# A change to a kernel

A Trainium2 kernel in raw Bass. Each change is traced through the code before it is run; then its result is given, and at the end why.

## The inputs

From the reference program:

~~~python
kernel_name = 'mk_prb_d1_jaxref_r4_fc8c6e'
_drawn_inputs = setup_inputs
def setup_inputs(seed: int=0):
    np.random.seed(seed)
    _w = jnp.asarray
    def _L0_attn_setup():
        import jax, jax.numpy as jnp
        import numpy as np
        H = 16
        D_IN = 512
        D_H = D_IN // H
        key = jax.random.key(seed)
        k1, k2, k3 = jax.random.split(key, 3)
        b, L = (2, 512)
        x = jax.random.normal(k1, (b, L, D_IN), dtype=jnp.float32)
        W_qkv = jax.random.normal(k2, (3 * D_IN, D_IN), dtype=jnp.float32) * D_IN ** (-0.5)
        W_o = jax.random.normal(k3, (D_IN, D_IN), dtype=jnp.float32) * D_IN ** (-0.5)
        return {'x': x, 'W_qkv': W_qkv, 'W_o': W_o}
    _L0_attn_in = _L0_attn_setup()
    def _L0_ffn_setup():
        import jax, jax.numpy as jnp
        import numpy as np
        EPS = 1e-06
        Q_B = 128.0
        def layer_norm(x):
            mean = jnp.mean(x, axis=-1, keepdims=True)
            var = jnp.var(x, axis=-1, keepdims=True)
            return (x - mean) / jnp.sqrt(var + EPS)
        def absmax_quant(x):
            gamma = jnp.max(jnp.abs(x), axis=-1, keepdims=True)
            x_hat = jnp.clip(x * Q_B / gamma, -Q_B + EPS, Q_B - EPS)
            return x_hat * gamma / Q_B
        def ternarize_weights(w):
            gamma = jnp.mean(jnp.abs(w))
            return jnp.sign(jnp.round(w / (gamma + EPS))) * gamma
        def bitlinear(x, w):
            xn = layer_norm(x)
            x_hat = xn + jax.lax.stop_gradient(absmax_quant(xn) - xn)
            w_hat = w + jax.lax.stop_gradient(ternarize_weights(w) - w)
            return jnp.einsum('bsd,od->bso', x_hat, w_hat)
        key = jax.random.key(seed)
        k1, k2, k3 = jax.random.split(key, 3)
        B, S, D = (4, 512, 512)
        x = jax.random.normal(k1, (B, S, D), dtype=jnp.float32)
        w_fc = jax.random.normal(k2, (4 * D, D), dtype=jnp.float32) / np.sqrt(D)
        w_proj = jax.random.normal(k3, (D, 4 * D), dtype=jnp.float32) / np.sqrt(4 * D)
        return {'x': x, 'w_fc': w_fc, 'w_proj': w_proj}
    _L0_ffn_in = _L0_ffn_setup()
    _d = {'L0_attn_x': _L0_attn_in['x'], 'L0_attn_W_qkv': _L0_attn_in['W_qkv'], 'L0_attn_W_o': _L0_attn_in['W_o'], 'L0_ffn_w_fc': _L0_ffn_in['w_fc'], 'L0_ffn_w_proj': _L0_ffn_in['w_proj']}
    _x0 = _d['L0_attn_x']
    _d['L0_attn_x'] = jax.random.normal(jax.random.fold_in(jax.random.key(seed), 1), (8, 1024, 512), dtype=_x0.dtype)
    del _x0
    return _d
def setup_inputs(seed=0):
    import zlib
    import numpy as np
    out = dict(_drawn_inputs(seed))
    spreads = {}
    factors = {}
    for name, (base, spread) in spreads.items():
        noise = np.random.default_rng([zlib.crc32(name.encode()), seed]).standard_normal(out[name].shape)
        drawn = base * np.exp(spread * noise) if base else spread * noise
        out[name] = jnp.asarray(drawn.astype(out[name].dtype))
    for name, factor in factors.items():
        out[name] = (out[name] * factor).astype(out[name].dtype)
    return out
~~~

## The kernel

This version passes the check below. Parts that the changes do not touch are left out, as marked.

~~~python
from contextlib import ExitStack
import concourse.bass as bass
from concourse import mybir
F32 = mybir.dt.float32
F32R = mybir.dt.float32r
F16 = mybir.dt.float16
ALU = mybir.AluOpType
ACT = mybir.ActivationFunctionType
AX = mybir.AxisListType
P = 128
B, L, D = 8, 1024, 512
H, DH = 16, 32
F = 4 * D
E3 = 3 * D
CD = D // P
CF = F // P
# ... lines 17 to 19 left out
BANK = 512
# ... lines 21 to 24 left out
HG = 4
GROUPS = B * H // HG
KT_N = L // P
UNITS = 2 * KT_N
STACK = 3 * DH
AUG = STACK + 2
HEAD = L * DH
POOLED = 6
def lin(g, k, c=0):
    if isinstance(g, int):
        return k * g + c
    r, a, o = g
    return r * (a * k) + (o * k + c)
def shift(g, d):
    return g + d if isinstance(g, int) else (g[0], g[1], g[2] + d)
def wait(eng, sem, value):
    if not isinstance(value, int) or value > 0:
        eng.wait_ge(sem, value)
def weight_stage(nc, W_qkv, W_o, w_fc, w_proj, keep):
    n_w = F * D
    with ExitStack() as ctx:
        sb = lambda name, shape, dt=F32: ctx.enter_context(nc.sbuf_tensor(name, shape, dt))
        sem = lambda name: ctx.enter_context(nc.semaphore(name))
        wqkv = sb("wqkv_rows", [P, 12, D])
        wo = sb("wo_rows", [P, 4, D])
        wfc = sb("wfc_rows", [P, CF, D])
        wproj = sb("wproj_rows", [P, CD, F])
        t1 = sb("ternary_fc_rows", [P, CF, D], F16)
        t2 = sb("ternary_proj_rows", [P, CD, F], F16)
        id32 = keep["id32"]
        id16 = sb("id16", [P, P], F16)
        ones16 = sb("ones16", [P, P], F16)
        part = sb("per_partition", [P, 4])
        total = sb("over_partitions", [P, 4])
        thr = sb("thresholds", [P, 6])
        ps = ctx.enter_context(nc.psum_tensor("weight_psum", [P, 4, BANK], F32))
        ps16 = ctx.enter_context(nc.psum_tensor("weight_psum16", [P, 3, 2 * BANK], F16))
        psw = ctx.enter_context(nc.psum_tensor("colsum_psum", [P, BANK], F32))
        ld = {k: sem(f"loaded_{k}") for k in ("qkv", "fc", "o", "proj")}
        ident, parts, reduced, step = sem("ident"), sem("parts"), sem("reduced"), sem("vector_step")
# ... lines 65 to 73 left out
        def _(sp):
# ... lines 75 to 79 left out
        def _(pool):
            nc.gpsimd.memset(id32[:], 0.0)
            nc.gpsimd.memset(id16[:], 0.0).then_inc(ident, 1)
            pool.wait_ge(ident, 1)
            for m in (id32, id16):
                nc.gpsimd.affine_select(out=m[:], in_=m[:], compare_op=ALU.not_equal, fill=1.0, base=0,
                                        pattern=[[-1, P]], channel_multiplier=1).then_inc(ident, 1)
            for k, value in enumerate((-0.5, EPS_LN, EPS_BIT)):
                nc.gpsimd.memset(keep["powers"][:, 4 * k:4 * k + 4], value)
            nc.gpsimd.memset(ones16[:], 1.0)
            nc.gpsimd.memset(keep["ones32"][:], 1.0).then_inc(ident, 1)
            for k, op in enumerate((bass.bass_isa.ReduceOp.max, bass.bass_isa.ReduceOp.add, bass.bass_isa.ReduceOp.add)):
                pool.wait_ge(parts, k + 1)
                nc.gpsimd.partition_all_reduce(total[:, k:k + 1], part[:, k:k + 1], P, op).then_inc(reduced, 1)
        @block.vector
        def _(dve):
            count = [0]
            def link(ins):
                count[0] += 1
                ins.then_inc(step, 1)
                dve.wait_ge(step, count[0])
            dve.wait_ge(ld["qkv"], 16)
            nc.vector.tensor_reduce(part[:, 0:1], wqkv[:], axis=AX.XY, op=ALU.max,
                                    apply_absolute_value=True).then_inc(parts, 1)
# ... lines 104 to 107 left out
            def low_parts():
                for u, (c, j) in enumerate(u32):
# ... lines 110 to 113 left out
            def ternary(k, name, rows, out, thr0, gamma):
                dve.wait_ge(ld[name], 16)
                flat = rows[:].rearrange("p a b -> p (a b)")
                nc.vector.tensor_reduce(part[:, k:k + 1], rows[:], axis=AX.XY, op=ALU.add,
                                        apply_absolute_value=True).then_inc(parts, 1)
# ... lines 119 to 139 left out
        def _(pe):
            pe.wait_ge(ident, 4)
            pe.wait_ge(ld["qkv"], 16)
            for u, (c, j) in enumerate(u32):
                wait(pe, free32, u - 3)
                for r in range(4):
                    last = nc.tensor.transpose(ps[:, u % 4, r * P:(r + 1) * P],
                                               wqkv[:, 4 * j + r, c * P:(c + 1) * P], id32[:])
                last.then_inc(full32, 1)
            def unit16(u, tiles):
                wait(pe, out16, u - 2)
                for r, tile in enumerate(tiles):
                    last = nc.tensor.transpose(ps16[:, u % 3, r * P:(r + 1) * P], tile, id16[:])
                last.then_inc(full16, 1)
# ... lines 154 to 162 left out
            for c in range(CD):
                for r in range(4):
                    last = nc.tensor.transpose(ps[:, c, r * P:(r + 1) * P], wo[:, r, c * P:(c + 1) * P], id32[:])
                last.then_inc(wo_full, 1)
            pe.wait_ge(out16, 16 + CF)
            for f in range(CF):
                last = nc.tensor.matmul(psw[:], ones16[:], keep["t2T"][:, f, :], start=(f == 0), stop=(f == CF - 1))
            last.then_inc(cs_full, 1)
        @block.scalar
        def _(act):
            act.wait_ge(scaled, 1)
            for u, (c, j) in enumerate(u32):
# ... lines 175 to 184 left out
def token_stage(nc, x, qkv_dram, yx_dram, keep):
# ... lines 186 to 188 left out
    with ExitStack() as ctx:
        sb = lambda name, shape, dt=F32: ctx.enter_context(nc.sbuf_tensor(name, shape, dt))
        sem = lambda name: ctx.enter_context(nc.semaphore(name))
        xs = sb("x_rows", [P, 2, 4, D])
        x2 = sb("x_normed", [P, 4, D])
# ... lines 194 to 202 left out
        cen = sb("centred", [P, D])
# ... lines 204 to 208 left out
        psA = ctx.enter_context(nc.psum_tensor("psA", [P, 4, BANK], F32))
        psB = ctx.enter_context(nc.psum_tensor("psB", [P, 2, BANK], F32))
        psC = ctx.enter_context(nc.psum_tensor("psC", [P, 2, BANK], F32))
# ... lines 212 to 215 left out
        x2_ready, t_full, xh_ready, xl_ready = sem("x2_ready"), sem("t_full"), sem("xh_ready"), sem("xl_ready")
        a_full, g_ready, sq_ready = sem("a_full"), sem("g_ready"), sem("sq_ready")
# ... lines 218 to 235 left out
        def turn(t, k):
            return k * (t // 2) if isinstance(t, int) else t[0] * k + (t[2] // 2) * k
        def at(t):
            return t if isinstance(t, int) else t[0] * t[1] + t[2]
        @block.sync
        def _(sp):
            sp.dma_start(xs[:, 0], x_v[0]).then_inc(x_loaded[0], 16)
            def body(t, s, has_next):
                if has_next:
                    nxt = shift(t, 1)
                    wait(sp, y_stored[1 - s], turn(nxt, 16))
                    sp.dma_start(xs[:, 1 - s], x_v[at(nxt)]).then_inc(x_loaded[1 - s], 16)
# ... lines 248 to 257 left out
        def _(pool):
# ... lines 259 to 276 left out
            def body(t, s, has_next):
                if has_next:
                    norm(shift(t, 1), 1 - s)
                for j in range(1, UNITS1):
                    pool.wait_ge(g_ready, lin(t, UNITS1, j + 1))
                    if j == 1:
                        wait(pool, st_full, lin(t, 1))
# ... lines 284 to 292 left out
        def _(dve):
            def stats(t, s):
                dve.wait_ge(x_loaded[s], turn(t, 16) + 16)
                for i in range(4):
                    last = nc.vector.bn_stats(bn[:, i, :], xs[:, s, i, :])
                last.then_inc(bn_done, 1)
                dve.wait_ge(bn_done, lin(t, 1, 1))
                nc.vector.memset(sm[:, 7, 0:1], 0.0)
                for i in range(4):
                    last = nc.vector.bn_aggr(mv[:, i, :], bn[:, i, :])
                last.then_inc(mv_ready, 1)
            def normed(t, s):
                dve.wait_ge(pool_step, lin(t, PS, PS))
                dve.wait_ge(mv_ready, lin(t, 1, 1))
                wait(dve, t_full, lin(t, 4))
                for i in range(4):
                    last = nc.vector.tensor_scalar(x2[:, i, :], xs[:, s, i, :], mv[:, i, 0:1], sm[:, 6, i:i + 1],
                                                   ALU.subtract, ALU.mult)
                last.then_inc(x2_ready, 1)
# ... lines 312 to 316 left out
            def add_square(t, j):
                dve.wait_ge(sq_ready, lin(t, UNITS1, j + 1))
                if j == 1:
                    wait(dve, st_full, lin(t, 1))
# ... lines 321 to 324 left out
            def body(t, s, has_next):
                if has_next:
                    stats(shift(t, 1), 1 - s)
                wait(dve, y_full, lin(t, 4))
                for j in range(UNITS1):
                    dve.wait_ge(g_ready, lin(t, UNITS1, j + 1))
                    pair = slice(2 * j, 2 * j + 2)
                    gj = g[:, j % 4, :].rearrange("p (a b) -> p a b", a=2)
                    nc.vector.tensor_scalar(hh[:, pair, :], gj, S["inv1"], None, ALU.mult).then_inc(hh_ready, 1)
# ... lines 334 to 336 left out
                    nc.vector.scalar_tensor_tensor(hl[:, pair, :], gj, S["inv1"], hh[:, pair, :],
                                                   ALU.mult, ALU.subtract).then_inc(hl_ready, 1)
                    if j == 4 and has_next:
                        normed(shift(t, 1), 1 - s)
                add_square(t, UNITS1 - 1)
                if has_next:
                    low(shift(t, 1), 1 - s)
# ... lines 344 to 362 left out
                for i in range(4):
# ... lines 364 to 366 left out
                    else:
                        wait(dve, y_ready, lin(t, 4))
# ... lines 369 to 378 left out
        def _(act):
            def high(t, s):
                for c in range(CD):
                    act.wait_ge(t_full, lin(t, 4, c + 1))
                    nc.scalar.copy(xh[:, s, c, :], psC[:, (1 - s + c) % 2, :]).then_inc(xh_ready, 1)
            def square(t, j):
# ... lines 385 to 387 left out
                else:
                    wait(act, sq_added, lin(t, last_adds))
                nc.scalar.activation(sq[:, j % 2, :], g[:, j % 4, :], ACT.Square).then_inc(sq_ready, 1)
            def body(t, s, has_next):
                for j in range(UNITS1):
                    act.wait_ge(a_full, lin(t, UNITS1, j + 1))
# ... lines 394 to 396 left out
                    else:
                        wait(act, hl_ready, lin(t, UNITS1, j - 3))
                        wait(act, g_added, lin(t, last_adds, j - 3))
# ... lines 400 to 404 left out
                for u in range(12):
                    i, third = divmod(u, THIRDS)
                    if u == 6 and has_next:
                        high(shift(t, 1), 1 - s)
                    act.wait_ge(b_full, lin(t, 12, u + 1))
                    if third == 0:
                        wait(act, qkv_stored[i % 2], lin(t, 32, 16 * (i // 2)))
# ... lines 412 to 417 left out
        def _(pe):
            def transposes(t, s, first=False):
                pe.wait_ge(x2_ready, lin(t, 1, 1))
                for c in range(CD):
                    if c >= 2:
                        pe.wait_ge(xl_ready, lin(t, 4, c - 1))
                    elif not first:
                        wait(pe, cen_ready, lin(t, 4, c - 5))
                    for i in range(4):
                        last = nc.tensor.transpose(psC[:, (1 - s + c) % 2, i * P:(i + 1) * P],
                                                   x2[:, i, c * P:(c + 1) * P], keep["id32"][:])
                    last.then_inc(t_full, 1)
            def body(t, s, has_next):
                pe.wait_ge(xl_ready, lin(t, 4, 4))
                for j in range(UNITS1):
                    wait(pe, g_ready, lin(t, UNITS1, j - 1))
                    for b in range(2):
                        f = 2 * j + b
                        for c in range(CD):
                            w = keep["t1T"][:, c, f * P:(f + 1) * P]
                            for k, xx in enumerate((xh, xl)):
                                last = nc.tensor.matmul(psA[:, 2 * (j % 2) + b, :], w, xx[:, s, c, :],
                                                        start=(c == 0 and k == 0), stop=(c == CD - 1 and k == 1))
                    last.then_inc(a_full, 1)
                for u in range(12):
                    i, third = divmod(u, THIRDS)
                    if u == 6 and has_next:
                        transposes(shift(t, 1), 1 - s)
                    wait(pe, b_out, lin(t, 12, u - 1))
                    cols = slice(third * BANK, (third + 1) * BANK)
                    terms = [(xx, ww, c) for c in range(CD) for xx, ww in ((xh, "wh"), (xh, "wl"), (xl, "wh"))]
                    for k, (xx, ww, c) in enumerate(terms):
                        last = nc.tensor.matmul(psB[:, u % 2, :], xx[:, s, c, i * P:(i + 1) * P], keep[ww][:, c, cols],
                                                start=(k == 0), stop=(k == len(terms) - 1))
                    last.then_inc(b_full, 1)
                pe.wait_ge(g_added, lin(t, last_adds, last_adds))
                pe.wait_ge(sq_added, lin(t, last_adds, last_adds))
                if has_next:
                    pe.wait_ge(xl_ready, lin(t, 4, 8))
                else:
                    pe.wait_ge(cen_ready, lin(t, 4))
                for q, acc in enumerate((gacc, sqacc)):
                    for i in range(4):
                        for b in range(2):
                            last = nc.tensor.matmul(psC[:, (s + 4) % 2, 4 * q + i:4 * q + i + 1],
                                                    acc[:, b * BANK + i * P:b * BANK + (i + 1) * P],
                                                    keep["ones32"][:, 0:1], start=(b == 0), stop=(b == 1))
                last.then_inc(st_full, 1)
                pe.wait_ge(hl_ready, lin(t, UNITS1, UNITS1))
                for i in range(4):
                    if i == 1:
                        pe.wait_ge(st_out, lin(t, 1, 1))
                    elif i >= 2:
                        pe.wait_ge(cen_ready, lin(t, 4, i - 1))
                    for f in range(CF):
                        for k, h in enumerate((hh, hl)):
                            last = nc.tensor.matmul(psC[:, (s + 5 + i) % 2, :], h[:, f, i * P:(i + 1) * P],
                                                    keep["t2T"][:, f, :], start=(f == 0 and k == 0),
                                                    stop=(f == CF - 1 and k == 1))
# ... lines 477 to 489 stand in the diff
    blocks = qkv_dram.rearrange("t e -> (t e)").rearrange("(m h p x) -> m p h x", h=HG, p=P, x=HEAD // P)
    with ExitStack() as ctx:
        sb = lambda name, shape, dt=F32: ctx.enter_context(nc.sbuf_tensor(name, shape, dt))
        sem = lambda name: ctx.enter_context(nc.semaphore(name))
        qn = sb("q_rows", [P, HG, KT_N, DH])
        kn = sb("k_rows", [P, HG, KT_N, DH])
        v = sb("v_rows", [P, 2, HG, KT_N, DH])
        qs = sb("q_stack", [P, 2, KT_N, 3, DH])
        ks = sb("k_stack", [P, 2, KT_N, 3, DH])
        qT = sb("q_stackT", [P, 2, HG, L], F32R)
        kT = sb("k_stackT", [P, 2, HG, L], F32R)
        pr = sb("probs", [P, 8, HG, BANK])
        acc = sb("probs_sum", [P, 2, HG, BANK])
        oraw = sb("out_raw", [P, 2, BANK])
        rden = sb("inverse_denominators", [P, BANK])
        on = sb("out_normed", [P, 2, BANK])
        mx = sb("half_maxima", [P, HG, KT_N, 2])
        nm = sb("negated_maxima", [P, 2, KT_N])
        au = sb("maxima_parts", [P, 2, 2, KT_N])
        rows = sb("maxima_rows", [2 * KT_N, 2, P])
        psX = ctx.enter_context(nc.psum_tensor("scores_for_maxima", [P, 2, BANK], F32))
        psS = ctx.enter_context(nc.psum_tensor("scores", [P, 2, 2, BANK], F32))
        psO = ctx.enter_context(nc.psum_tensor("outputs", [P, BANK], F32))
        psM = ctx.enter_context(nc.psum_tensor("misc", [P, BANK], F32))
        qk_loaded, v_loaded = sem("qk_loaded"), [sem("v_loaded0"), sem("v_loaded1")]
        ones_set = sem("ones_set")
        hi_ready, lo_ready = sem("hi_ready"), sem("lo_ready")
        t_full, t_out = sem("stacks_transposed"), sem("stacksT_ready")
        x_full, max_done, aug_step = sem("max_scores_full"), sem("max_done"), sem("maxima_step")
        a_full, rows_ready = sem("maxima_transposed"), sem("maxima_rows_ready")
        aug_loaded = [sem(f"maxima_loaded{h}") for h in range(HG)]
        s_full, exp_done, pv_done = sem("scores_full"), sem("exp_done"), sem("pv_done")
        added = sem("probs_added")
        d_full, d_out, oraw_out, on_ready = sem("den_full"), sem("den_out"), sem("out_raw_ready"), sem("out_normed_ready")
        ot_stored = [sem("ot_stored0"), sem("ot_stored1")]
        block = ctx.enter_context(nc.Block())
        def slot(g):
            return g % 2 if isinstance(g, int) else g[2] % 2
        def turn(g, k):
            return k * (g // 2) if isinstance(g, int) else g[0] * k + (g[2] // 2) * k
        def at(g):
            return g if isinstance(g, int) else g[0] * g[1] + g[2]
        def groups(eng, body):
            body(-1, False, True)
            body(0, True, True)
            with eng.Fori(0, (GROUPS - 4) // 2) as m:
                body((m, 2, 1), True, True)
                body((m, 2, 2), True, True)
# ... lines 538 to 543 stand in the diff
                    if (e[0] != "D" and nxt) or (e[0] == "D" and cur and not (e[1] and first))]
        def freed(g, e):
            if e[0] == "T":
                return t_out, lin(shift(g, 1), 4 * HG, 4 * e[1] + e[2] + 1)
            if e[0] == "A":
                return rows_ready, lin(shift(g, 1), HG, e[1] + 1)
            return d_out, lin(shift(g, -e[1]), 2, e[2] + 1)
        @block.sync
        def _(sp):
            def load_block(dst, g, section):
                group = at(g)
                return sp.dma_start(dst.rearrange("p h i d -> p h (i d)"), blocks[group + (group // 4) * 8 + 4 * section])
            def load_qk(g):
                wait(sp, lo_ready, lin(g, 2 * HG))
                load_block(qn[:], g, 0).then_inc(qk_loaded, 16)
                load_block(kn[:], g, 1).then_inc(qk_loaded, 16)
            def load_maxima(g, h):
                sp.wait_ge(rows_ready, lin(g, HG, h + 1))
                sp.dma_start(qT[STACK:AUG, slot(g), h, :].bitcast(F32).rearrange("a (i c) -> a i c", c=P),
                             rows[:, h % 2, :]).then_inc(aug_loaded[h], 16)
            def store_ot(g, hf):
                sp.wait_ge(on_ready, lin(g, 2, hf + 1))
                sp.dma_start(ot_dram[at(g)][hf], on[:, hf, :]).then_inc(ot_stored[hf], 16)
            def body(g, cur, nxt):
                n = shift(g, 1)
                if nxt:
                    wait(sp, pv_done, lin(g, UNITS))
                    load_block(v[:, slot(n)], n, 2).then_inc(v_loaded[slot(n)], 16)
                for w in range(UNITS):
                    for e in misc(g, w, cur, nxt):
                        if e[0] == "A":
# ... lines 575 to 581 stand in the diff
            store_ot(GROUPS - 1, 1)
            for hf in range(2):
                sp.wait_ge(ot_stored[hf], 16 * GROUPS)
        @block.gpsimd
        def _(pool):
            nc.gpsimd.memset(qT[96:P, :, :, :].bitcast(F32), 0.0)
            nc.gpsimd.memset(kT[96:P, :, :, :].bitcast(F32), 1.0).then_inc(ones_set, 1)
            def body(g, cur, nxt):
                if not cur:
                    return
                for hf in range(2):
                    wait(pool, d_full, lin(g, 2, hf - 1))
                    for j in range(1, POOLED):
                        pool.wait_ge(exp_done, lin(g, 2 * UNITS, 2 * (8 * hf + j) + 2))
                        if j > 1:
                            pool.wait_ge(added, lin(g, 2 * (POOLED - 1), (POOLED - 1) * hf + j - 1))
                        nc.gpsimd.tensor_tensor(acc[:, hf], pr[:, 0] if j == 1 else acc[:, hf], pr[:, j],
                                                ALU.add).then_inc(added, 1)
            groups(pool, body)
        @block.scalar
        def _(act):
            def build(g, h):
                act.wait_ge(qk_loaded, lin(g, 32, 32))
                wait(act, t_full, lin(g, 4 * HG, 4 * h - 4))
                for src, dst, step in ((kn, ks, 2), (qn, qs, 1)):
                    hi = dst[:, h % 2].bitcast(F32R)[:, :, 0:step + 1:step, :]
                    nc.scalar.copy(hi, src[:, h].unsqueeze(2).to_broadcast([P, KT_N, 2, DH])).then_inc(hi_ready, 1)
            def exp(g, w, hp):
                act.wait_ge(s_full, lin(g, 2 * UNITS, 2 * w + hp + 1))
                if hp == 0:
                    j, q = w % 8, w // 8 - 1
                    wait(act, pv_done, lin(g, UNITS, w - 7))
                    if j < POOLED:
                        wait(act, added, lin(g, 2 * (POOLED - 1), (POOLED - 1) * q + max(j, 1)))
                    else:
                        wait(act, d_full, lin(g, 2, q + 1))
                nc.scalar.activation(pr[:, w % 8, 2 * hp:2 * hp + 2, :], psS[:, hp], ACT.Exp,
                                     scale=scale).then_inc(exp_done, 1)
            def evacuate(g, h, q):
                act.wait_ge(t_full, lin(g, 4 * HG, 4 * h + q + 1))
                dst = (kT, qT)[q // 2]
                nc.scalar.copy(dst[0:STACK, slot(g), h, (q % 2) * BANK:(q % 2 + 1) * BANK],
                               psM[0:STACK, :]).then_inc(t_out, 1)
            def out_raw(g, hf):
                act.wait_ge(pv_done, lin(g, UNITS, 8 * hf + 8))
                wait(act, on_ready, lin(g, 2, hf - 1))
                nc.scalar.copy(oraw[:, hf, :], psO[:]).then_inc(oraw_out, 1)
            def body(g, cur, nxt):
# ... lines 630 to 637 stand in the diff
                        evacuate(n, e[1], e[2])
                    if cur:
# ... lines 640 to 652 stand in the diff
        def _(dve):
            def build(g, h):
                for k, (src, dst, hi, lo) in enumerate(((kn, ks, 0, 1), (qn, qs, 0, 2))):
                    dve.wait_ge(hi_ready, lin(g, 2 * HG, 2 * h + k + 1))
                    nc.vector.tensor_tensor(dst[:, h % 2].bitcast(F32R)[:, :, lo, :], src[:, h], dst[:, h % 2, :, hi, :],
                                            ALU.subtract).then_inc(lo_ready, 1)
            def maximum(g, r):
                dve.wait_ge(x_full, lin(g, per_head * HG, r + 1))
                h, t, kh = r // per_head, r % per_head // 2, r % 2
                nc.vector.tensor_reduce(mx[:, h, t, kh:kh + 1], psX[:, r % 2, :], axis=AX.X, op=ALU.max).then_inc(max_done, 1)
            def split_maxima(g, h):
                dve.wait_ge(max_done, lin(g, per_head * HG, per_head * (h + 1)))
                wait(dve, a_full, lin(g, HG, h - 1))
                nc.vector.tensor_reduce(nm[:, h % 2, :], mx[:, h], axis=AX.X, op=ALU.max, negate=True).then_inc(aug_step, 1)
                dve.wait_ge(aug_step, lin(g, 3 * HG, 3 * h + 1))
                nc.vector.tensor_copy(au[:, h % 2, 0, :].bitcast(F32R), nm[:, h % 2, :]).then_inc(aug_step, 1)
                dve.wait_ge(aug_step, lin(g, 3 * HG, 3 * h + 2))
                nc.vector.tensor_tensor(au[:, h % 2, 1, :].bitcast(F32R), nm[:, h % 2, :], au[:, h % 2, 0, :],
                                        ALU.subtract).then_inc(aug_step, 1)
            def copy_rows(g, h):
                dve.wait_ge(a_full, lin(g, HG, h + 1))
                wait(dve, aug_loaded[h % 2 + 2 * (1 - h // 2)], lin(g, 16, 16 * (h // 2)))
                nc.vector.tensor_copy(rows[:, h % 2, :], psM[0:2 * KT_N, 0:P]).then_inc(rows_ready, 1)
            def normalise(g, hf):
                dve.wait_ge(d_full, lin(g, 2, hf + 1))
                wait(dve, on_ready, lin(g, 2, hf))
                nc.vector.reciprocal(rden[:], psM[:]).then_inc(d_out, 1)
                dve.wait_ge(d_out, lin(g, 2, hf + 1))
                dve.wait_ge(oraw_out, lin(g, 2, hf + 1))
                wait(dve, ot_stored[hf], lin(g, 16))
                nc.vector.tensor_tensor(on[:, hf, :], oraw[:, hf, :], rden[:], ALU.mult).then_inc(on_ready, 1)
            def body(g, cur, nxt):
# ... lines 685 to 709 stand in the diff
        def _(pe):
            def scores(g, w, hp):
                hf, i = divmod(w, KT_N)
                wait(pe, exp_done, lin(g, 2 * UNITS, 2 * w + hp - 1))
                if w == 0:
                    if hp == 0:
                        pe.wait_ge(t_out, lin(g, 4 * HG, 4 * HG))
                    for h in (2 * hp, 2 * hp + 1):
                        pe.wait_ge(aug_loaded[h], lin(g, 16, 16))
                for k in range(2):
                    h = 2 * hp + k
# ... lines 721 to 737 stand in the diff
                    pe.wait_ge(t_out, lin(g, 4 * HG, 4 * h + 4))
# ... lines 739 to 811 stand in the diff
    out_v = out.rearrange("b (p f i) d -> b f p i d", p=P, f=2, i=4)
    with ExitStack() as ctx:
        sb = lambda name, shape, dt=F32: ctx.enter_context(nc.sbuf_tensor(name, shape, dt))
        sem = lambda name: ctx.enter_context(nc.semaphore(name))
        ot = sb("attention_out", [P, 2, HG, BANK])
        y = sb("x_plus_ffn", [P, 2, 4, D])
        ps = ctx.enter_context(nc.psum_tensor("projected", [P, 4, BANK], F32))
        loaded = [sem("ot_loaded0"), sem("ot_loaded1")]
        y_loaded = [sem("y_loaded0"), sem("y_loaded1")]
        stored = [sem("out_stored0"), sem("out_stored1")]
        full, summed = sem("projection_full"), sem("summed")
        block = ctx.enter_context(nc.Block())
        @block.sync
        def _(sp):
            def load(b, f, k):
                sp.dma_start(ot[:, f], ot_v[b][f]).then_inc(loaded[f], 16)
                sp.dma_start(y[:, f], yx_v[b][f]).then_inc(y_loaded[f], 16)
            load(0, 0, 0)
            load(0, 1, 0)
            with sp.Fori(1, B) as b:
                for f in range(2):
                    sp.wait_ge(summed, b * 8 + (4 * f - 4))
                    sp.dma_start(out_v[b - 1][f], y[:, f]).then_inc(stored[f], 16)
                    sp.dma_start(ot[:, f], ot_v[b][f]).then_inc(loaded[f], 16)
                    sp.wait_ge(stored[f], b * 16)
                    sp.dma_start(y[:, f], yx_v[b][f]).then_inc(y_loaded[f], 16)
            for f in range(2):
                sp.wait_ge(summed, 8 * B - 4 + 4 * f)
                sp.dma_start(out_v[B - 1][f], y[:, f]).then_inc(stored[f], 16)
            for f in range(2):
                sp.wait_ge(stored[f], 16 * B)
        @block.tensor
        def _(pe):
            def body(b):
                for f in range(2):
                    pe.wait_ge(loaded[f], lin(b, 16, 16))
                    for i in range(4):
                        wait(pe, summed, lin(b, 8, 4 * f + i - 3))
                        for c in range(CD):
                            last = nc.tensor.matmul(ps[:, i, :], ot[:, f, c, i * P:(i + 1) * P], keep["woT"][:, c, :],
                                                    start=(c == 0), stop=(c == CD - 1))
                        last.then_inc(full, 1)
# ... lines 854 to 857 left out
        def _(dve):
# ... lines 859 to 864 left out
def build(nc, x, W_qkv, W_o, w_fc, w_proj, out):
    qkv_dram = nc.dram_tensor("qkv_scratch", (B * L, E3), F32).ap()
    yx_dram = nc.dram_tensor("x_plus_ffn_scratch", (B * L, D), F32).ap()
    ot_dram = nc.dram_tensor("attention_scratch", (GROUPS, 2, P, BANK), F32).ap()
    with ExitStack() as ctx:
        sb = lambda name, shape, dt=F32: ctx.enter_context(nc.sbuf_tensor(name, shape, dt))
        keep = {
            "id32": sb("id32", [P, P]), "ones32": sb("ones32", [P, 32]), "powers": sb("powers_and_epsilons", [P, 12]),
            "woT": sb("woT", [P, CD, D]),
        }
        scalars = sb("scalars", [P, 8])
        names = ("scale", "unscale", "gamma1", "gamma2", "inv1", "ninv1", "gamma12")
        keep["scal"] = {k: scalars[:, j:j + 1] for j, k in enumerate(names)}
        with ExitStack() as weights:
            wsb = lambda name, shape, dt: weights.enter_context(nc.sbuf_tensor(name, shape, dt))
            keep["wh"] = wsb("wqkvT_hi", [P, CD, E3], F16)
            keep["wl"] = wsb("wqkvT_lo", [P, CD, E3], F16)
            keep["t1T"] = wsb("ternary_fcT", [P, CD, F], F16)
            keep["t2T"] = wsb("ternary_projT", [P, CF, D], F16)
            keep["colsum"] = wsb("ternary_proj_sums", [P, D], F32)
            weight_stage(nc, W_qkv, W_o, w_fc, w_proj, keep)
            token_stage(nc, x.rearrange("b l d -> (b l) d"), qkv_dram, yx_dram, keep)
        attention_stage(nc, qkv_dram, ot_dram, keep)
        output_stage(nc, ot_dram, yx_dram, out, keep)
_INS = ["L0_attn_x", "L0_attn_W_qkv", "L0_attn_W_o", "L0_ffn_w_fc", "L0_ffn_w_proj"]
def kernel(**inputs):
# ... lines 891 to 895 left out
    for name in _INS:
        a = np.ascontiguousarray(inputs[name])
        arrays[f"in_{name}"] = a
        args.append(nc.dram_tensor(f"in_{name}", a.shape, mybir.dt.from_np(a.dtype), kind="ExternalInput").ap())
    out = nc.dram_tensor("out_0", (B, L, D), F32, kind="ExternalOutput").ap()
    build(nc, *args, out)
    r = run_bass_kernel_spmd(nc, [arrays], core_ids=[0])
    return r.results[0]["out_0"]
~~~

## The check

Each version is built for the chip and then run in the instruction-level simulator with its race detector on. The run must end, and the outputs must be finite and agree with the reference within bounds. A version can fail by a data race, a semaphore race, a deadlock, NaN or inf, wrong values, a read of memory that it has not written, or a refusal by the build. The simulator fills memory that was never written with NaN and refuses most reads of bytes that still belong to an earlier tile.

## Change 1, to the kernel above

~~~diff
--- before.py
+++ after.py
@@ -477,13 +477,13 @@
                     last.then_inc(y_full, 1)
             transposes(0, 0, first=True)
             steps(pe, body)
-MISC = {1: [("T", 0, 0), ("T", 0, 1), ("T", 0, 2)], 2: [("T", 0, 3), ("D", 1, 1)],
-        3: [("T", 1, 0), ("T", 1, 1)], 4: [("T", 1, 2), ("T", 1, 3)],
-        5: [("T", 2, 0), ("T", 2, 1)], 6: [("T", 2, 2), ("T", 2, 3)],
-        7: [("A", 0), ("T", 3, 0)], 8: [("T", 3, 1), ("T", 3, 2)], 9: [("T", 3, 3)],
-        10: [("A", 1), ("D", 0, 0)], 12: [("A", 2)], 15: [("A", 3)]}
-MAXIMA = [0, 0, 0] + [6] * 9 + [5] * 2 + [0] * 2
-BUILD = {0: [0, 1], 3: [2], 5: [3]}
+MISC = {0: [("T", 0, 0), ("T", 0, 1), ("T", 0, 2), ("T", 0, 3)], 1: [("D", 1, 1)],
+        2: [("T", 1, 0), ("T", 1, 1)], 3: [("T", 1, 2), ("T", 1, 3)],
+        5: [("T", 2, 0), ("T", 2, 1), ("A", 0)], 6: [("T", 2, 2), ("T", 2, 3)],
+        7: [("T", 3, 0), ("T", 3, 1)], 8: [("T", 3, 2), ("T", 3, 3), ("A", 1)],
+        10: [("D", 0, 0)], 11: [("A", 2)], 14: [("A", 3)]}
+MAXIMA = [0] + [5] * 12 + [4] + [0] * 2
+BUILD = {1: (1, 2), 4: (1, 3), 8: (2, 0), 10: (2, 1)}
 def attention_stage(nc, qkv_dram, ot_dram, keep):
     per_head = 2 * KT_N
     scale = DH ** -0.5
@@ -538,6 +538,10 @@
             body(GROUPS - 3, True, True)
             body(GROUPS - 2, True, True)
             body(GROUPS - 1, True, False)
+        def builds(g, w, nxt):
+            ahead, h = BUILD.get(w, (0, 0))
+            last = isinstance(g, int) and g + ahead >= GROUPS
+            return (shift(g, ahead), h) if ahead and nxt and not last else None
         def misc(g, w, cur, nxt):
             first = isinstance(g, int) and g <= 0
             return [e for e in MISC.get(w, [])
@@ -575,7 +579,7 @@
                             load_maxima(n, e[1])
                         elif e[0] == "D":
                             store_ot(shift(g, -e[1]), e[2])
-                    if w == 6 and nxt and not (isinstance(g, int) and g == GROUPS - 2):
+                    if w == 5 and nxt and not (isinstance(g, int) and g == GROUPS - 2):
                         load_qk(shift(g, 2))
             load_qk(0)
             groups(sp, body)
@@ -630,8 +634,6 @@
                 n = shift(g, 1)
                 for w in range(UNITS):
                     stacks = [e for e in misc(g, w, cur, nxt) if e[0] == "T"]
-                    if nxt and w == 0:
-                        build(n, 0)
                     if cur:
                         exp(g, w, 0)
                     for e in stacks[:1]:
@@ -640,13 +642,14 @@
                         exp(g, w, 1)
                     for e in stacks[1:]:
                         evacuate(n, e[1], e[2])
-                    for h in BUILD.get(w, []) if nxt else []:
-                        if h:
-                            build(n, h)
+                    if builds(g, w, nxt):
+                        build(*builds(g, w, nxt))
                     if cur and w == 0 and not (isinstance(g, int) and g == 0):
                         out_raw(shift(g, -1), 1)
                     if cur and w == 8:
                         out_raw(g, 0)
+            build(0, 0)
+            build(0, 1)
             groups(act, body)
             out_raw(GROUPS - 1, 1)
         @block.vector
@@ -685,25 +688,22 @@
                 n = shift(g, 1)
                 r = 0
                 for w in range(UNITS):
-                    todo = MAXIMA[w] if nxt else 0
-                    entries = [e for e in misc(g, w, cur, nxt) if e[0] != "T"]
-                    for k in range(todo):
+                    for k in range(MAXIMA[w] if nxt else 0):
                         maximum(n, r)
                         r += 1
                         if r % per_head == 0:
                             split_maxima(n, r // per_head - 1)
-                        if k == 2:
-                            for e in entries[:1]:
-                                finish(g, e)
-                    for e in entries[1 if todo > 2 else 0:]:
+                    for e in misc(g, w, cur, nxt):
                         finish(g, e)
-                    for h in BUILD.get(w, []) if nxt else []:
-                        build(n, h)
+                    if builds(g, w, nxt):
+                        build(*builds(g, w, nxt))
             def finish(g, e):
                 if e[0] == "A":
                     copy_rows(shift(g, 1), e[1])
-                else:
+                elif e[0] == "D":
                     normalise(shift(g, -e[1]), e[2])
+            build(0, 0)
+            build(0, 1)
             groups(dve, body)
             normalise(GROUPS - 1, 1)
         @block.tensor
@@ -721,17 +721,19 @@
                     last = nc.tensor.matmul(psS[:, hp, k, :], kT[0:AUG, slot(g), h, i * P:(i + 1) * P],
                                             qT[0:AUG, slot(g), h, hf * BANK:(hf + 1) * BANK], start=True, stop=True)
                 last.then_inc(s_full, 1)
-            def outputs(g, w):
+            def outputs(g, w, pairs=(0, 1)):
                 hf, i = divmod(w, KT_N)
-                pe.wait_ge(exp_done, lin(g, 2 * UNITS, 2 * w + 2))
-                if w == 0:
-                    pe.wait_ge(v_loaded[slot(g)], turn(g, 16) + 16)
-                if i == 0:
-                    wait(pe, oraw_out, lin(g, 2, hf))
-                for h in range(HG):
+                if 0 in pairs:
+                    pe.wait_ge(exp_done, lin(g, 2 * UNITS, 2 * w + 2))
+                    if w == 0:
+                        pe.wait_ge(v_loaded[slot(g)], turn(g, 16) + 16)
+                    if i == 0:
+                        wait(pe, oraw_out, lin(g, 2, hf))
+                for h in [2 * k + j for k in pairs for j in range(2)]:
                     last = nc.tensor.matmul(psO[32 * h:32 * h + 32, :], v[:, slot(g), h, i, :], pr[:, w % 8, h, :],
                                             start=(i == 0), stop=(i == KT_N - 1))
-                last.then_inc(pv_done, 1)
+                if 1 in pairs:
+                    last.then_inc(pv_done, 1)
             def max_scores(g, r):
                 h, t, kh = r // per_head, r % per_head // 2, r % 2
                 if r % per_head == 0:
@@ -739,73 +741,71 @@
                 wait(pe, max_done, lin(g, per_head * HG, r - 1))
                 nc.tensor.matmul(psX[:, r % 2, :], qT[0:STACK, slot(g), h, t * P:(t + 1) * P],
                                  kT[0:STACK, slot(g), h, kh * BANK:(kh + 1) * BANK], start=True, stop=True).then_inc(x_full, 1)
-            def entry(g, e, before):
-                n = shift(g, 1)
-                if before:
-                    wait(pe, *before)
+            def transposes(g, h, q):
+                pe.wait_ge(lo_ready, lin(g, 2 * HG, 2 * h + q // 2 + 1))
+                src = (ks, qs)[q // 2][:, h % 2].rearrange("p i r d -> p i (r d)")
+                for k in range(4):
+                    last = nc.tensor.transpose(psM[0:STACK, k * P:(k + 1) * P], src[:, 4 * (q % 2) + k, :], keep["id32"][:])
+                last.then_inc(t_full, 1)
+            def maxima_rows(g, h):
+                pe.wait_ge(aug_step, lin(g, 3 * HG, 3 * h + 3))
+                nc.tensor.transpose(psM[0:2 * KT_N, 0:P], au[:, h % 2].rearrange("p a i -> p (a i)"),
+                                    keep["id32"][:]).then_inc(a_full, 1)
+            den_parts = KT_N - POOLED + 1
+            def denominators(g, hf, k):
+                if k == 0:
+                    pe.wait_ge(exp_done, lin(g, 2 * UNITS, UNITS * (hf + 1)))
+                part = pr[:, POOLED + k] if k < den_parts - 1 else acc[:, hf]
+                if k == den_parts - 1:
+                    pe.wait_ge(added, lin(g, 2 * (POOLED - 1), (POOLED - 1) * (hf + 1)))
+                for h in range(HG):
+                    last = nc.tensor.matmul(psM[32 * h:32 * h + 32, :], keep["ones32"][:, 0:32], part[:, h, :],
+                                            start=(k == 0), stop=(k == den_parts - 1))
+                if k == den_parts - 1:
+                    last.then_inc(d_full, 1)
+            def entry(g, e):
                 if e[0] == "T":
-                    _, h, q = e
-                    pe.wait_ge(lo_ready, lin(n, 2 * HG, 2 * h + q // 2 + 1))
-                    src = (ks, qs)[q // 2][:, h % 2].rearrange("p i r d -> p i (r d)")
-                    for k in range(4):
-                        last = nc.tensor.transpose(psM[0:STACK, k * P:(k + 1) * P], src[:, 4 * (q % 2) + k, :], keep["id32"][:])
-                    last.then_inc(t_full, 1)
-                elif e[0] == "A":
-                    h = e[1]
-                    pe.wait_ge(aug_step, lin(n, 3 * HG, 3 * h + 3))
-                    nc.tensor.transpose(psM[0:2 * KT_N, 0:P], au[:, h % 2].rearrange("p a i -> p (a i)"),
-                                        keep["id32"][:]).then_inc(a_full, 1)
-                else:
-                    denominators(shift(g, -e[1]), e[2])
-                return freed(g, e)
-            def denominators(g, hf):
-                pe.wait_ge(exp_done, lin(g, 2 * UNITS, UNITS * (hf + 1)))
-                pe.wait_ge(added, lin(g, 2 * (POOLED - 1), (POOLED - 1) * (hf + 1)))
-                parts = [acc[:, hf]] + [pr[:, j] for j in range(POOLED, KT_N)]
-                for k, part in enumerate(parts):
-                    for h in range(HG):
-                        last = nc.tensor.matmul(psM[32 * h:32 * h + 32, :], keep["ones32"][:, 0:32], part[:, h, :],
-                                                start=(k == 0), stop=(k == len(parts) - 1))
-                last.then_inc(d_full, 1)
+                    return [lambda: transposes(shift(g, 1), e[1], e[2])]
+                if e[0] == "A":
+                    return [lambda: maxima_rows(shift(g, 1), e[1])]
+                return [lambda k=k: denominators(shift(g, -e[1]), e[2], k) for k in range(den_parts)]
             def body(g, cur, nxt):
                 n = shift(g, 1)
-                before = None
-                if not (isinstance(g, int) and g < 0):
-                    before = freed(shift(g, -1), ("A", 3))
+                first = isinstance(g, int) and g == 0
+                before = None if isinstance(g, int) and g < 0 else freed(shift(g, -1), ("A", 3))
                 r = 0
                 for w in range(UNITS):
-                    entries = misc(g, w, cur, nxt)
+                    extra = []
+                    for e in misc(g, w, cur, nxt):
+                        own = entry(g, e)
+                        if before:
+                            own[0] = lambda f=own[0], b=before: (wait(pe, *b), f())
+                        before = freed(g, e)
+                        extra.append(own)
+                    work = []
                     if cur:
-                        scores(g, w, 0)
-                        scores(g, w, 1)
-                    for e in entries[:1]:
-                        before = entry(g, e, before)
+                        prev = (g, w - 1) if w else (shift(g, -1), UNITS - 1)
+                        work = [lambda: scores(g, w, 0), lambda: scores(g, w, 1)]
+                        if w or not first:
+                            work += [lambda: outputs(*prev, (0,)), lambda: outputs(*prev, (1,))]
+                    stacks = [x for own in extra if len(own) == 1 for x in own]
+                    sums = [x for own in extra if len(own) > 1 for x in own]
+                    order = []
+                    for k in range(max(len(work), len(stacks))):
+                        order += work[k:k + 1] + stacks[k:k + 1]
+                    order += sums
                     todo = MAXIMA[w] if nxt else 0
-                    for k in range(todo):
-                        max_scores(n, r)
-                        r += 1
-                        if k == 2:
-                            for e in entries[1:2]:
-                                before = entry(g, e, before)
-                            if cur:
-                                finish_unit(g, w)
-                    if todo <= 2:
-                        for e in entries[1:2]:
-                            before = entry(g, e, before)
-                        if cur:
-                            finish_unit(g, w)
-                    for e in entries[2:]:
-                        before = entry(g, e, before)
-            def finish_unit(g, w):
-                if w:
-                    outputs(g, w - 1)
-                elif not (isinstance(g, int) and g == 0):
-                    outputs(shift(g, -1), UNITS - 1)
+                    for k, step in enumerate(order or [lambda: None]):
+                        step()
+                        while r < sum(MAXIMA[:w]) + todo * (k + 1) // max(len(order), 1):
+                            max_scores(n, r)
+                            r += 1
             pe.wait_ge(ones_set, 1)
             groups(pe, body)
             outputs(GROUPS - 1, UNITS - 1)
             wait(pe, *freed(GROUPS - 1, ("D", 0, 0)))
-            denominators(GROUPS - 1, 1)
+            for k in range(den_parts):
+                denominators(GROUPS - 1, 1, k)
 def output_stage(nc, ot_dram, yx_dram, out, keep):
     ot_v = ot_dram.rearrange("(b g) f p q -> b f p g q", g=HG)
     yx_v = yx_dram.rearrange("(b p f i) d -> b f p i d", p=P, f=2, i=4)
~~~

### Trace

1. The diff, hunk by hunk.
 - `MISC`, `MAXIMA`, `BUILD`: new schedule of psM users (T, A, D), psX maxima and stack builds; `BUILD` now gives (groups ahead, head).
 - `builds()`: picks the target group, or None at the end.
 - sync: `load_qk(shift(g, 2))` moves from w=6 to w=5 (qn, kn, `qk_loaded`, `lo_ready`).
 - scalar: the build at w=0 goes, `builds` comes, with a prologue `build(0, 0)`, `build(0, 1)` (ks, qs, `hi_ready`).
 - vector: maxima, then misc entries, then build; the same prologue.
 - tensor: `outputs` is split by head pairs (psO, `pv_done`); entries become closures; denominators have 3 parts with acc last (psM, `d_full`); `order` interleaves; the tail loops over k.

2. Build sequence. The prologue gives (0,0),(0,1). Body -1 gives (0,2) at w=1, (0,3) at w=4, (1,0) at w=8, (1,1) at w=10. Body 0 gives (1,2),(1,3),(2,0),(2,1). Body 30 gives (31,2),(31,3); `g + ahead >= GROUPS` stops group 32. Body 29 gives (31,0),(31,1). The loop runs m=0..13, so g=1..28, and its builds reach 30 at most. Every head of 0..31 is built once and in order, on both engines, so `lin(g, 2 * HG, 2 * h + k + 1)` on `hi_ready` names the right increment.

3. Can a build overwrite ks/qs still to be transposed? ACT waits `t_full` for `lin(g, 4 * HG, 4 * h - 4)`. Build (g+1,2) at w=1 needs 16(g+1)+4: all T(0,*), which PE issues in w=0. (g+1,3) at w=4 needs +8: T(1,3) is at w=3. (g+2,0) at w=8 needs 16(g+2)-4: T(2,3) of g+1, at w=6. (g+2,1) at w=10 needs 16(g+2): T(3,3), at w=8. Each covers the last reader of slot h%2 and each producer is issued earlier. The vector low part waits for `hi_ready`, so it inherits that order.

4. Can `load_qk` overwrite qn/kn too early? It waits `lo_ready` >= 8(g+2), hence all builds of groups up to g+1, the last at w=4. Vector counts `lo_ready` only after scalar's hi copy, so both readers are covered. In body -1 the wait is 8 and loads group 1. Builds of (g+2,0) wait `qk_loaded` >= 32(g+2)+32, the full total of both DMAs. The Trainium skill (DMA page) says only the full increment shows that data landed; no later pair is issued before this total is consumed.

5. Does SP reach that load? At w=5 it first runs `load_maxima(n, 0)`, which needs `rows_ready` 4n+1. Cumulative maxima are 5, 10, 15, 20 after w=1..4, so r=16 falls in w=4 and the split of head 0 precedes A0 at w=5. r=32 falls in w=7 (A1 at 8), r=48 in w=10 (A2 at 11), r=64 in w=13 (A3 at 14). The sum is 5*12+4=64, equal to 16*4. No A entry waits for a later split.

6. Stack availability. T(0,*) in body g use builds from body g-1 w=8; T(1,*) at w=2,3 use w=10; T(2,*) at w=5,6 use w=1; T(3,*) at w=7,8 use w=4. `max_scores` waits `t_out` at r=0 (w=1), 16 (w=4), 32 (w=7), 48 (w=10); the matching evacuations are at w=0, 3, 6 and 8.

7. psM exclusion. Each entry's first closure waits the previous entry's `freed`. Sums are executed after stacks, so might a D stand before a T within one w? D entries are alone at w=1 and w=10. Chain in w=0: T00 waits `rows_ready` 4(g+1), where `freed(shift(g,-1), ("A",3))` gives lin(g,4,4)=4g+4, the A3 rows for group g; T01..T03 wait successive `t_out`. D(1,1) waits `t_out` of T03, T(1,0) waits `d_out` 2g. In body 0 the D is filtered out and T03 stays `before`. In body 31 D(1,1) waits `rows_ready` 128. The tail waits `freed(31, D 0 0)` = 63. Defaults `f=own[0], b=before` and `k=k` bind values; `prev` is used within its own iteration.

8. Deadlock in w=0? PE: scores0, T00, scores1, T01, out(0,), T02, out(1,), T03. ACT: exp0, evac T00, exp1, evac T01, T02, T03, then `out_raw(g-1,1)`. The previous unit's output needs `exp_done` 32g, already issued by ACT. T01 needs evac T00, which follows exp0 only. No cycle. At w=5: scores0, T20, scores1, T21, out0, A0, out1; A0 needs evac T21, placed after exp1. At w=8 ACT runs evac T32, exp1, evac T33, build(g+2,0), `out_raw(g,0)`; PE needs the latter only at `outputs(g, 8)` in w=9, and the build depends on SP's w=5 load, which does not depend on w=9.

9. Split outputs. Pair 0 waits `exp_done` 2w+2, `v_loaded` and `oraw_out`; pair 1 has no wait, but follows it on PE. Does one `pv_done` from pair 1 cover pair 0? The Trainium skill (tensor engine page) states that matmuls complete in program order, so it does. Each head owns a 32-partition quadrant of psO, so `start=(i == 0)` of one head does not clear another's bits. Group g-1's last unit still precedes `outputs(g, 0)`, which waits `oraw_out` 2g.

10. Denominators. den_parts = 8-6+1 = 3: pr[6], pr[7], acc. k=0 starts, k=2 stops and increments `d_full`. The `added` wait of 10g+5(hf+1) now stands only before acc, its one reader of pool data. Is pr[6] overwritten early? exp w=6 waits `d_full` 2g, given by D(1,1) at w=1; exp w=14 waits 2g+1, given by D(0,0) at w=10. Pool's rewrite of acc[hf] waits `d_full` 2g+hf-1. Only psX matmuls interleave, in other banks. The starts are per quadrant.

11. qT/kT slot reuse. Slot(n) was last read by scores(g-1, 15). T00 now comes after scores(g,0,0), still behind those scores on PE, and evacuation waits `t_full`. The DMA into rows 96:98 follows A0 through `a_full` and `rows_ready`. The vector reads of mx finish at the `aug_step` wait before group n+1's maxima write it.

12. Vector order at w=1: five maxima, normalise(g-1,1), build(n,2). PE emits all five scores by its last step: todo*(k+1)//len reaches 5 at k=6 of 7. Normalise needs `oraw_out` 2g from ACT at w=0. At w=10 it needs 2g+1 from ACT at w=8. With an empty order, `[lambda: None]` emits all todo scores. Operands and shapes are unchanged, so no new legality question arises.

13. Weighing: the riskiest new access is the two-groups-ahead build over ks/qs and the reloaded qn/kn, closed by `t_full` at 4h-4 and `lo_ready` at 8(g+2). The early psM users are closed by the `before` chain. No cycle or unordered access was found in the printed lines; the forecast is a pass.

Verdict before the run: it passes the check (chance of passing: 89 in 100).

### Result

The version deadlocked.

~~~text
DeadlockException: Deadlock detected!
simulate(): machine quiescent with 6 timeline(s) still parked — deadlock:
  The program has branches, so an instruction said to be still to come may never run.
  Core 0: PE is stuck at I-11927 (EventSemaphore, just before kernel.py:742): stacksT_ready (Sem157) is 512 and must be >= 516. Everything found on this core that adds to it has run; ACT I-7125 (TensorCopy, kernel.py:627) is the last in program order.
  Core 0: PL is stuck at I-6058 (EventSemaphore, just before kernel.py:602): exp_done (Sem168) is 997 and must be >= 998. ACT I-7191 (Activation, kernel.py:622) would add 1, but ACT is stuck at it; 26 more instructions would add to it.
  Core 0: DVE is stuck at I-8824 (EventSemaphore, just before kernel.py:682): den_full (Sem171) is 62 and must be >= 63. PE I-12130 (Matmult, kernel.py:762) would add 1, but comes 131 instructions after I-11927, where PE is stuck; 1 more instruction would add to it.
  Core 0: ACT is stuck at I-7191 (Activation, kernel.py:622): scores_full (Sem167) is 997 and must be >= 998. PE I-11939 (Matmult, kernel.py:721) would add 1, but comes 7 instructions after I-11927, where PE is stuck; 26 more instructions would add to it.
  Core 0: SP is stuck at I-5804 (DMACopy, kernel.py:570): out_normed_ready (Sem174) is 62 and must be >= 63. DVE I-8829 (TensorTensor, kernel.py:686) would add 1, but comes 3 instructions after I-8824, where DVE is stuck; 1 more instruction would add to it.
~~~

## Trying a fix

PE waits for `stacksT_ready` (`t_out`) 516, while all 32 groups with 16 evacuations each supply 512. 516 is `lin(g, 4 * HG, 4 * h + 4)` for group 32, head 0, which does not exist. The call comes from `body(GROUPS - 1, True, False)`: `todo` is 0, but the new `while r < sum(MAXIMA[:w]) + ...` adds a base that ignores `nxt`. At w=2 it is 5 with r=0, so `max_scores(n, 0)` follows `scores(g, 2, 0)`. ACT then lacks `scores_full` 998 = 2*16*31 + 2*2 + 1 + 1; POOL, DVE and SP wait behind it. A repair must emit no maxima without a next group. Gating the `while` with `nxt` does so and keeps the interleaving elsewhere. The vector loop already has its own `if nxt`.

~~~diff
--- before.py
+++ after.py
@@ -798,5 +798,5 @@
                     for k, step in enumerate(order or [lambda: None]):
                         step()
-                        while r < sum(MAXIMA[:w]) + todo * (k + 1) // max(len(order), 1):
+                        while nxt and r < sum(MAXIMA[:w]) + todo * (k + 1) // max(len(order), 1):
                             max_scores(n, r)
                             r += 1
~~~

The last body now emits no `max_scores`, so `t_out` is never asked for more than 512; the other bodies are unchanged. The part not yet run has D(0,0) at w=10 give `d_full` 63, before exp w=14 needs it, and the tail waits `d_out` 63, then gives `d_full` 64 after `exp_done` 1024 and `added` 320. These counts close. The remaining risk is a fault in that last group or the output stage, which the deadlock hid. Chance of passing: 93 in 100.

The patched version passed the check.

The run confirms the cure: the last group and the output stage, hidden by the deadlock, also pass; the patched version was not run on a chip. The gate `nxt and` adds no wait and gives up no overlap, since every body with a next group issues the same instructions as before. The printed code shows no other place to mend, because the vector loop has its own `if nxt`.

## Why change 1 failed

A wait for at least a count needs producers that can reach it, so work switched off on the producing side must be switched off on the waiting side too. Here `misc` drops T entries without `nxt`, and PE's maxima have to stop under the same flag.

Before the change `for k in range(todo)` did that: with `todo` 0 it was empty, whatever earlier units had been due.

The rule comes from the code and the message: no remaining instruction adds to the awaited semaphore. The Trainium skill's page on debugging hangs lists unsatisfiable semaphore waits as a cause of hangs, so a chip would hang too (not run).

The trace in hindsight. Step 12 fell short: what it counts holds only in a body with a next group. It counted `todo*(k+1)//len` up to 5 at k=6, and for the empty order said that all `todo` scores are emitted. Both checks assume that `nxt` is True and that `r` has already reached `sum(MAXIMA[:w])`.

No step ran the `while` for group 31. Step 7 visited that body, but only for psM; step 2 closed the end case of the builds and left this one. The printed `todo = MAXIMA[w] if nxt else 0`, placed beside an ungated `sum(MAXIMA[:w])`, was the sign to follow.

Step 8's "No cycle" did not reach the body without a next group, and the hang needs no cycle, only a wait without a producer. Step 13's forecast of a pass was false, and it rests on this gap. The recounts of the builds, of the psM chain and of the 64 maxima stand.

To carry over. When a per-step `for k in range(todo)` becomes a catch-up loop against a cumulative target, run it by hand in the final body where the work is switched off, and check that either the loop itself or every term of its target is switched off with it.
